# A change to a kernel

A Trainium2 kernel in Tile for eight cores. Each change is traced through the code before it is run; then its result is given, and at the end why.

## The inputs

From the reference program:

~~~python
kernel_name = 'mk_macaron_d1_jaxref_r8_542a7a'
_drawn_inputs = setup_float32
def setup_float32(seed: int=0):
    np.random.seed(seed)
    _w = jnp.asarray
    def _L0_attn_setup():
        import jax, jax.numpy as jnp
        import numpy as np
        B, L, D, H = (4, 128, 128, 16)
        HD = D // H
        MAX_LEN = 128
        SCALE = HD ** 0.5
        def _rel_idx(seq_len):
            r = jnp.arange(seq_len)
            dist = r[None, :] - r[:, None]
            return jnp.clip(dist, -MAX_LEN, MAX_LEN) + MAX_LEN
        key = jax.random.key(0)
        ks = jax.random.split(key, 7)
        sd = 1.0 / np.sqrt(D)
        x = jax.random.normal(ks[0], (B, L, D), dtype=jnp.float32)
        Wq = jax.random.normal(ks[1], (D, D), dtype=jnp.float32) * sd
        Wk = jax.random.normal(ks[2], (D, D), dtype=jnp.float32) * sd
        Wv = jax.random.normal(ks[3], (D, D), dtype=jnp.float32) * sd
        Wo = jax.random.normal(ks[4], (D, D), dtype=jnp.float32) * sd
        pek = jax.random.normal(ks[5], (2 * MAX_LEN + 1, HD), dtype=jnp.float32) / np.sqrt(HD)
        pev = jax.random.normal(ks[6], (2 * MAX_LEN + 1, HD), dtype=jnp.float32) / np.sqrt(HD)
        return {'x': x, 'Wq': Wq, 'Wk': Wk, 'Wv': Wv, 'Wo': Wo, 'pek': pek, 'pev': pev}
    _L0_attn_in = _L0_attn_setup()
    def _L0_ffn_setup():
        import jax, jax.numpy as jnp
        import numpy as np
        B, S, D = (4, 512, 128)
        DD = 4 * D
        N_EXPERTS = 8
        CAPACITY = 1.0
        LN_EPS = 1e-05
        key = jax.random.key(0)
        ks = jax.random.split(key, 8)
        s1 = 1.0 / np.sqrt(D)
        s2 = 1.0 / np.sqrt(DD)
        return {'x': jax.random.normal(ks[0], (B, S, D), jnp.float32), 'gate_w': jax.random.normal(ks[1], (N_EXPERTS, D), jnp.float32) * 0.02, 'ln_w': jnp.ones((D,), jnp.float32), 'ln_b': jnp.zeros((D,), jnp.float32), 'fc1s': jax.random.normal(ks[2], (N_EXPERTS, DD, D), jnp.float32) * s1, 'b1s': jax.random.normal(ks[3], (N_EXPERTS, DD), jnp.float32) * s1, 'fc2s': jax.random.normal(ks[4], (N_EXPERTS, D, DD), jnp.float32) * s2, 'b2s': jax.random.normal(ks[5], (N_EXPERTS, D), jnp.float32) * s2}
    _L0_ffn_in = _L0_ffn_setup()
    _d = {'L0_attn_x': _L0_attn_in['x'], 'L0_attn_Wq': _L0_attn_in['Wq'], 'L0_attn_Wk': _L0_attn_in['Wk'], 'L0_attn_Wv': _L0_attn_in['Wv'], 'L0_attn_Wo': _L0_attn_in['Wo'], 'L0_attn_pek': _L0_attn_in['pek'], 'L0_attn_pev': _L0_attn_in['pev'], 'L0_ffn_gate_w': _L0_ffn_in['gate_w'], 'L0_ffn_ln_w': _L0_ffn_in['ln_w'], 'L0_ffn_ln_b': _L0_ffn_in['ln_b'], 'L0_ffn_fc1s': _L0_ffn_in['fc1s'], 'L0_ffn_b1s': _L0_ffn_in['b1s'], 'L0_ffn_fc2s': _L0_ffn_in['fc2s'], 'L0_ffn_b2s': _L0_ffn_in['b2s']}
    _x0 = _d['L0_attn_x']
    _d['L0_attn_x'] = jax.random.normal(jax.random.fold_in(jax.random.key(0), 1), (16, 256, 128), dtype=_x0.dtype)
    del _x0
    return _d
def setup_float32(seed=0):
    import zlib
    import numpy as np
    out = dict(_drawn_inputs(seed))
    spreads = {'L0_ffn_ln_w': (1.0, 0.6), 'L0_ffn_ln_b': (0.0, 0.8)}
    factors = {'L0_ffn_b1s': 8.0, 'L0_ffn_b2s': 8.0}
    for name, (base, spread) in spreads.items():
        noise = np.random.default_rng([zlib.crc32(name.encode()), seed]).standard_normal(out[name].shape)
        drawn = base * np.exp(spread * noise) if base else spread * noise
        out[name] = jnp.asarray(drawn.astype(out[name].dtype))
    for name, factor in factors.items():
        out[name] = (out[name] * factor).astype(out[name].dtype)
    return out
def setup_inputs():
    return {k: jnp.asarray(v).astype(jnp.bfloat16) for k, v in setup_float32(0).items()}
~~~

## The kernel

This version passes the check below. Parts that the changes do not touch are left out, as marked.

~~~python
import numpy as np
import concourse.bass as bass
from concourse import mybir
F32 = mybir.dt.float32
F16 = mybir.dt.float16
BF = mybir.dt.bfloat16
ACT = mybir.ActivationFunctionType
ALU = mybir.AluOpType
AX = mybir.AxisListType
GROUPS = [list(range(8))]
EPS = 1e-5
ROUNDS = 6
WAYS = 17
STAGE = 3
CORES = ("core_a", "core_b", "hbm")
def input_shard_spec():
    return {
        "L0_attn_x": (CORES, None, None),
        "L0_ffn_fc1s": (CORES, None, None),
        "L0_ffn_fc2s": (CORES, None, None),
    }
class Ctx:
    pass
def bcast(ap, dim, n):
    return ap.unsqueeze(dim).broadcast_to(list(ap.shape[:dim]) + [n] + list(ap.shape[dim:]))
def setup(k):
    nc, tc, cst, stg, ps, ins = k.nc, k.tc, k.cst, k.stg, k.ps, k.ins
    k.x_sb = cst.tile([128, 4, 128], BF, name="x_sb")
    fc1n = stg.tile([128, 4, 128], BF, name="fc1n")
    fc2n = stg.tile([128, 512], BF, name="fc2n")
    gln = stg.tile([10, 128], BF, name="gln")
    b1n = stg.tile([8, 512], BF, name="b1n")
    b2n = stg.tile([8, 128], BF, name="b2n")
    wn = {n: stg.tile([128, 128], BF, name="n" + n) for n in ("Wq", "Wk", "Wv", "Wo")}
    ekn = stg.tile([128, 3, 2, 64], BF, name="ekn")
    k.pvn = pvn = stg.tile([128, 2048], BF, name="pvn")
# ... lines 37 to 46 left out
    tab = nc.dram_tensor("pe_tab", [2, 391, 8], BF)
# ... lines 48 to 51 left out
    k.idb = cst.tile([128, 128], BF, name="idb")
    nc.gpsimd.memset(k.idb[:], 0.0)
    nc.gpsimd.affine_select(k.idb[:], k.idb[:], pattern=[[-1, 128]], compare_op=ALU.not_equal, fill=1.0, base=0, channel_multiplier=1)
    k.idf = cst.tile([128, 128], F32, name="idf")
    nc.gpsimd.memset(k.idf[:], 0.0)
    nc.gpsimd.affine_select(k.idf[:], k.idf[:], pattern=[[-1, 128]], compare_op=ALU.not_equal, fill=1.0, base=0, channel_multiplier=1)
    k.blk = cst.tile([128, 128], F32, name="blk")
    nc.gpsimd.memset(k.blk[:], 1.0)
    bv = k.blk[:].rearrange("p (j s) -> p j s", s=8)
    nc.gpsimd.affine_select(bv, bv, pattern=[[-8, 16], [0, 8]], compare_op=ALU.is_ge, fill=0.0, base=0, channel_multiplier=1)
    nc.gpsimd.affine_select(bv, bv, pattern=[[8, 16], [0, 8]], compare_op=ALU.is_ge, fill=0.0, base=7, channel_multiplier=-1)
    hm = k.blk[:].rearrange("p (h s) -> p h s", s=8)[:, :, 0]
    k.hmr = stg.tile([128, 16], F32, name="hmr")
    nc.gpsimd.memset(k.hmr[:], 1.0)
    nc.gpsimd.affine_select(k.hmr[:], k.hmr[:], pattern=[[8, 16]], compare_op=ALU.is_ge, fill=0.0, base=-120, channel_multiplier=1)
    nc.gpsimd.affine_select(k.hmr[:], k.hmr[:], pattern=[[-8, 16]], compare_op=ALU.is_ge, fill=0.0, base=127, channel_multiplier=-1)
    jint = stg.tile([128, 1], mybir.dt.int32, name="jint")
    nc.gpsimd.iota(jint[:], pattern=[[0, 1]], base=8, channel_multiplier=1)
    k.onesf = cst.tile([128, 1], F32, name="onesf")
    nc.vector.memset(k.onesf[:], 1.0)
    k.mhalf = cst.tile([128, 8], F32, name="mhalf")
    nc.vector.memset(k.mhalf[:], -0.5)
    ones = stg.tile([128, 128], BF, name="ones")
    nc.vector.memset(ones[:], 1.0)
    k.ones1 = cst.tile([1, 128], F32, name="ones1")
    nc.vector.memset(k.ones1[:], 1.0)
    warm = stg.tile([1, 1], F32, name="warm")
    k.warm = warm
    nc.scalar.activation(warm[:], k.ones1[0:1, 0:1], ACT.Exp)
    xTp = ps.tile([128, 4, 128], BF, name="xTp", tag="mid")
    for i in range(4):
        nc.tensor.transpose(xTp[:, i, :], k.x_sb[:, i, :], k.idb[:])
    k.xT0 = cst.tile([128, 4, 128], BF, name="xT0")
    nc.scalar.copy(k.xT0[:], xTp[:])
    w1 = stg.tile([128, 512], BF, name="w1")
    w2 = stg.tile([128, 512], BF, name="w2")
    t1 = ps.tile([128, 4, 128], BF, name="t1", tag="mid")
# ... lines 89 to 91 left out
    gl = cst.tile([128, 10], F32, name="gl")
    k.gwB = cst.tile([128, 8], BF, name="gwB")
    k.gsum = cst.tile([128, 8], F32, name="gsum")
    k.gwT, k.lnT = gl[:, 0:8], gl[:, 8:10]
    def gate_consts():
        tg = ps.tile([128, 10], BF, name="tg", tag="sm")
        nc.tensor.transpose(tg[:], gln[:], k.idb[0:10, 0:10])
        nc.vector.tensor_copy(k.gwB[:], tg[:, 0:8])
        nc.vector.tensor_copy(gl[:], tg[:])
        gs = ps.tile([128, 8], F32, name="gs", tag="sm")
        nc.tensor.matmul(gs[:], lhsT=ones[:], rhs=k.gwB[:], start=True, stop=True)
        nc.vector.tensor_copy(k.gsum[:], gs[:])
    k.gate_consts = gate_consts
    def send1():
        cc, s1 = k.cc, k.sems.pop(0)
        i1 = cc.remote_dma_broadcast_einops(k.W1[:], w1[:], remote_sem=s1, repeat="R p f -> S p R f")
        cc.wait_inc(s1, i1, acquire=[k.W1[:]])
    k.send1 = send1
    def send2():
        t2 = ps.tile([128, 4, 128], BF, name="t2", tag="mid")
        f2 = fc2n[:].rearrange("d (p a) -> d a p", a=4)
        for a in range(4):
            nc.tensor.transpose(t2[:, a, :], f2[:, a, :], k.idb[:])
        nc.scalar.copy(w2[:], t2[:].rearrange("p a f -> p (a f)"))
        cc, s2 = k.cc, k.sems.pop(0)
        i2 = cc.remote_dma_broadcast_einops(k.W2[:], w2[:], remote_sem=s2, repeat="R p f -> S p R f")
        cc.wait_inc(s2, i2, acquire=[k.W2[:]])
    k.send2 = send2
    def tables():
        k.b16 = cst.tile([128, 16], F16, name="b16")
        nc.vector.tensor_copy(k.b16[:], hm)
        nc.vector.tensor_scalar(jint[:], jint[:], 3, None, op0=ALU.logical_shift_right)
        jf = stg.tile([128, 1], F32, name="jf")
        nc.vector.tensor_copy(jf[:], jint[:])
        k.jst = cst.tile([128, ROUNDS], F32, name="jst")
        for r in range(ROUNDS):
            nc.vector.tensor_scalar(k.jst[:, r:r + 1], jf[:], float(WAYS) ** -(r + 1), None, op0=ALU.mult)
    k.tables = tables
    def biases():
        k.b1T = cst.tile([128, 4, 8], F32, name="b1T")
        tb1 = ps.tile([128, 4, 8], BF, name="tb1", tag="mid")
        b1v = b1n[:].rearrange("e (p a) -> e a p", a=4)
        for a in range(4):
            nc.tensor.transpose(tb1[:, a, :], b1v[:, a, :], k.idb[0:8, 0:8])
        nc.vector.tensor_copy(k.b1T[:], tb1[:])
    k.biases = biases
    def tps(dst, src, rows, cols, tag="sm"):
        t = ps.tile([cols, rows], BF, name="tp", tag=tag)
        nc.tensor.transpose(t[:], src, k.idb[0:rows, 0:rows])
        nc.vector.tensor_copy(dst, t[:])
    k.im = stg.tile([32, 4], F32, name="im")
    k.rep = stg.tile([8, 32], BF, name="rep")
    def consts_x():
        nc.vector.tensor_reduce(k.im[:], k.idf[0:32, 0:32].rearrange("p (e i) -> p i e", i=4), axis=AX.X, op=ALU.max)
        nc.vector.tensor_copy(k.rep[:].rearrange("p (e i) -> p e i", i=4), bcast(k.idf[0:8, 0:8], 2, 4))
    k.consts_x = consts_x
    def consts_a():
        b2p = ps.tile([32, 128], F32, name="b2p", tag="sm")
        nc.tensor.matmul(b2p[:], lhsT=k.rep[:], rhs=b2n[:], start=True, stop=True)
        k.b2x = cst.tile([32, 4, 128], BF, name="b2x")
        nc.vector.tensor_tensor(k.b2x[:], bcast(b2p[:], 1, 4), bcast(k.im[:], 2, 128), op=ALU.mult)
    k.consts_a = consts_a
    def qkvo():
        k.WT = cst.tile([128, 4, 128], BF, name="WT")
        t = ps.tile([128, 4, 128], BF, name="tw", tag="sm")
        for j, n in enumerate(("Wq", "Wk", "Wv", "Wo")):
            nc.tensor.transpose(t[:, j, :], wn[n][:], k.idb[:])
        nc.vector.tensor_copy(k.WT[:], t[:])
        k.WqT, k.WkT, k.WvT, k.WoT = [k.WT[:, j, :] for j in range(4)]
    k.consts_q = qkvo
    def consts_m():
        k.mcol = cst.tile([128, 8], F32, name="mcol")
        nc.vector.tensor_reduce(k.mcol[:], hm.rearrange("p (c m) -> p m c", m=8), axis=AX.X, op=ALU.max)
        mr = stg.tile([128, 8], F32, name="mr")
        nc.vector.tensor_reduce(mr[:], k.hmr[:].rearrange("p (c m) -> p m c", m=8), axis=AX.X, op=ALU.max)
        k.mrev = cst.tile([128, 64], F32, name="mrev")
        nc.vector.tensor_copy(k.mrev[:].rearrange("p (q r) -> p q r", r=8), bcast(mr[:], 1, 8))
        k.bm = cst.tile([128, 2], F32, name="bm")
        nc.vector.tensor_reduce(k.bm[:], hm.rearrange("p (r b s) -> p b r s", b=2, s=2), axis=AX.XY, op=ALU.max)
        rbm = stg.tile([128, 8], F32, name="rbm")
        nc.vector.tensor_reduce(rbm[:], hm.rearrange("p (c s) -> p c s", s=2), axis=AX.X, op=ALU.max)
        hs = stg.tile([128, 16], F32, name="hs")
        nc.vector.tensor_reduce(hs[:], k.idf[:].rearrange("p (c h) -> p h c", h=16), axis=AX.X, op=ALU.max)
        k.SelZ = cst.tile([128, 8, 16, 8], BF, name="SelZ")
        k.WqR = cst.tile([128, 16, 8, 8], BF, name="WqR")
        nc.gpsimd.tensor_copy(k.WqR[:], bcast(k.WqT.rearrange("p (h d) -> p h d", d=8), 2, 8))
        hsb = stg.tile([128, 16, 8], BF, name="hsb")
        nc.gpsimd.tensor_copy(hsb[:], bcast(hs[:], 2, 8))
        k.hsb, k.rbm = hsb, rbm
    k.consts_m = consts_m
    def consts_z():
        nc.gpsimd.tensor_tensor(k.SelZ[:].rearrange("p c h d -> p c (h d)"), bcast(k.hsb[:].rearrange("p h d -> p (h d)"), 1, 8), bcast(k.rbm[:], 2, 128), op=ALU.mult)
    k.consts_z = consts_z
    def consts_b(after):
        nc.vector.tensor_copy(pvn[0:1, 0:1], after)
        for c in range(2):
            nc.sync.dma_start(out=ekn[:, :, c, :], in_=bass.AP(tensor=ta.tensor, offset=ta.offset, ap=[[8, 128], [1024, 3], [1, 64]]))
        nc.sync.dma_start(out=pvn[:], in_=bass.AP(tensor=ta.tensor, offset=ta.offset + 391 * 8 + 56, ap=[[8, 128], [1, 2048]]))
        k.wor = stg.tile([128, 8, 8, 16], BF, name="wor")
        nc.gpsimd.tensor_copy(k.wor[:], bcast(wn["Wo"][:].rearrange("o (h d) -> o d h", d=8), 2, 8))
        k.PVS = cst.tile([128, 64, 33], BF, name="PVS")
        nc.gpsimd.memset(k.PVS[:, :, 32:33], 1.0)
        k.V1 = cst.tile([128, 4, 16, 32], BF, name="V1")
        nc.gpsimd.memset(k.V1[:], 0.0)
    k.consts_b = consts_b
    def consts_p():
        nc.gpsimd.tensor_copy(k.PVS[:, :, 0:32], pvn[:].rearrange("p (c m) -> p c m", m=32))
    k.consts_p = consts_p
    def consts_c():
        k.EK = cst.tile([128, 384], BF, name="EK")
        t = ps.tile([128, 3, 128], BF, name="tek", tag="sm")
        for t_ in range(3):
            nc.tensor.transpose(t[:, t_, :], ekn[:, t_].rearrange("p c d -> p (c d)"), k.idb[:])
        nc.vector.tensor_copy(k.EK[:], t[:].rearrange("p t c -> p (t c)"))
    k.consts_c = consts_c
    k.WoZ = cst.tile([128, 8, 128], BF, name="WoZ")
    def consts_d(dq=0):
        t = ps.tile([128, 4, 128], BF, name="tz", tag="sm")
        for j in range(4):
            nc.tensor.transpose(t[:, j, :], k.wor[:, 4 * dq + j].rearrange("o c h -> o (c h)"), k.idb[:])
        nc.vector.tensor_copy(k.WoZ[:, 4 * dq:4 * dq + 4, :], t[:])
    k.consts_d = consts_d
    k.consts_e = lambda: consts_d(1)
def warm(k, n, tag="big"):
    t = k.ps.tile([128, 512], F32, name="warm", tag=tag)
    for _ in range(n):
        k.nc.tensor.matmul(t[:], lhsT=k.idb[:], rhs=k.xT0[:].rearrange("p i t -> p (i t)"), start=True, stop=True, skip_group_check=True)
def stats(k, x, two):
    nc, wk = k.nc, k.wk
    st = wk.tile([128, 4, 6], F32, name="bst", tag="bst")
    mv = wk.tile([128, 4, 2], F32, name="bmv", tag="bmv")
# ... lines 223 to 226 left out
    ve = wk.tile([128, 2, 4], F32, name="ve", tag="ve")
    nc.vector.tensor_scalar(ve[:, 0], mv[:, :, 1], EPS, None, op0=ALU.add)
    n = 1
    if two:
        nc.vector.scalar_tensor_tensor(ve[:, 1], ve[:, 0], EPS, mv[:, :, 1], op0=ALU.mult, op1=ALU.add)
        n = 2
    rs = wk.tile([128, 2, 4], F32, name="rs", tag="rs")
    for a in reversed(range(n)):
        nc.gpsimd.tensor_tensor(rs[:, a], ve[:, a], k.mhalf[:, 0:4], op=ALU.pow)
    return mv, rs
def ffn(k, x, xs, xT, xout, first):
    nc, tc, wk, ps = k.nc, k.tc, k.wk, k.ps
    mv, rs = stats(k, xs, True)
    if not first:
        k.nc.scalar.copy(x[:], xs[:])
    if first:
        k.send1()
        k.gate_consts()
    lg = ps.tile([128, 4, 8], F32, name="lg", tag="sm")
    for i in range(4):
        nc.tensor.matmul(lg[:, i, :], lhsT=xT[:, i, :], rhs=k.gwB[:] if first else k.gwT, start=True, stop=True)
    mg = wk.tile([128, 4, 8], F32, name="mg", tag="mg")
    warm(k, 3 if first else 4)
    nc.vector.tensor_tensor(mg[:], bcast(mv[:, :, 0], 2, 8), bcast(k.gsum[:], 1, 4), op=ALU.mult)
    nc.vector.tensor_tensor(mg[:], lg[:], mg[:], op=ALU.subtract)
    mx = wk.tile([128, 4], F32, name="mx", tag="mx")
    nc.vector.tensor_reduce(mx[:], mg[:], axis=AX.X, op=ALU.max)
    ex = wk.tile([128, 4, 8], F32, name="ex", tag="ex")
    nc.vector.tensor_tensor(ex[:], mg[:], bcast(mx[:], 2, 8), op=ALU.subtract)
    if first:
        k.biases()
        k.send2()
        warm(k, 3)
        k.tables()
    ab = wk.tile([128, 3, 4], F32, name="ab", tag="ab")
    nc.vector.scalar_tensor_tensor(ab[:, 2], mv[:, :, 0], -1.0, rs[:, 1], op0=ALU.mult, op1=ALU.mult)
    yn = wk.tile([128, 4, 128], BF, name="yn", tag="yn")
    tpy = ps.tile([128, 512], BF, name="tpy", tag="mid")
    for i in range(4):
        if i % 2 == 0:
            nc.vector.tensor_scalar(yn[:, i, :], x[:, i, :], mv[:, i, 0:1], rs[:, 1, i:i + 1], op0=ALU.subtract, op1=ALU.mult)
        else:
            nc.scalar.activation(yn[:, i, :], x[:, i, :], ACT.Identity, scale=rs[:, 1, i:i + 1], bias=ab[:, 2, i:i + 1])
    for i in (0, 2, 1, 3):
        nc.tensor.transpose(tpy[:, i * 128:(i + 1) * 128], yn[:, i, :], k.idb[:])
    nc.vector.tensor_tensor(ex[:], ex[:], bcast(rs[:, 0], 2, 8), op=ALU.mult)
    nc.scalar.activation(ex[:], ex[:], ACT.Exp)
    nc.scalar.activation(k.warm[:], k.ones1[0:1, 0:1], ACT.Gelu_apprx_tanh)
    yT = wk.tile([128, 512], BF, name="yT", tag="yT")
    nc.vector.tensor_scalar(yT[:], tpy[:], k.lnT[:, 0:1], k.lnT[:, 1:2], op0=ALU.mult, op1=ALU.add)
    sm = wk.tile([128, 4], F32, name="sm_", tag="sm_")
    nc.vector.tensor_reduce(sm[:], ex[:], axis=AX.X, op=ALU.add)
    nc.vector.reciprocal(sm[:], sm[:])
    p = wk.tile([128, 8, 4], F32, name="p", tag="p")
    nc.vector.tensor_tensor(p[:], ex[:].rearrange("p i e -> p e i"), bcast(sm[:], 1, 8), op=ALU.mult)
    sr = wk.tile([128, 512], F32, name="sr", tag="sr")
    cn = wk.tile([128, ROUNDS], F16, name="cn", tag="cn")
    n = wk.tile([128, ROUNDS], F32, name="n", tag="n")
    ljs = wk.tile([128, ROUNDS], F32, name="ljs", tag="ljs")
    w = wk.tile([128, 8, 4], F32, name="w", tag="w")
    wT = wk.tile([32, 128], BF, name="wT", tag="wT")
    def compare(r):
        jk = wk.tile([128, 512], BF, name="jk", tag="jk")
        nc.vector.tensor_scalar(jk[:], sr[:], th[:, r:r + 1], None, op0=ALU.is_ge, op1=ALU.add, accum_out=cn[:, r:r + 1])
        if r + 1 < ROUNDS:
            nc.vector.tensor_tensor(ljs[:, r:r + 1], lo[:, r:r + 1], k.jst[:, r + 1:r + 2], op=ALU.add)
    def spread():
        nc.sync.dma_start(out=sr[:], in_=bass.AP(tensor=rcv[:, :].tensor, offset=rcv[:, :].offset, ap=[[0, 16], [512, 8], [1, 512]]))
    def count(r):
        step = float(WAYS) ** -(r + 1)
        c = ps.tile([128, 16], F32, name="c", tag="sm")
        nc.tensor.matmul(c[:], lhsT=cn[:, r:r + 1].broadcast_to([128, 128]), rhs=k.b16[:], start=True, stop=True)
        ge = wk.tile([128, 16], F32, name="ge", tag="ge")
        nc.vector.tensor_scalar(ge[:], c[:], 511.5, None, op0=ALU.is_ge, op1=ALU.add, accum_out=n[:, r:r + 1])
        if r + 1 < ROUNDS:
            nc.vector.tensor_scalar(th[:, r + 1:r + 2], n[:, r:r + 1], step, ljs[:, r:r + 1], op0=ALU.mult, op1=ALU.add)
        nc.vector.tensor_scalar(lo[:, r + 1:r + 2], n[:, r:r + 1], step, lo[:, r:r + 1], op0=ALU.mult, op1=ALU.add)
        if r + 1 < ROUNDS:
            compare(r + 1)
        else:
            inc = cc.remote_dma_broadcast_einops(tr[:], lo[0:1, ROUNDS:ROUNDS + 1], remote_sem=st, repeat="R p c -> S p (R c)")
            cc.wait_inc(st, inc, acquire=[tr[:]])
    def weigh():
        tb = ps.tile([128, 8], F32, name="tb", tag="sm")
        nc.tensor.matmul(tb[:], lhsT=k.ones1[:], rhs=tr[:], start=True, stop=True)
        nc.vector.tensor_tensor(w[:], p[:], bcast(tb[:], 2, 4), op=ALU.is_ge)
        nc.vector.tensor_tensor(w[:], w[:], p[:], op=ALU.mult)
    def weigh_t():
        wTp = ps.tile([32, 128], F32, name="wTp", tag="sm")
        nc.tensor.transpose(wTp[:], w[:].rearrange("p e i -> p (e i)"), k.idf[:])
        nc.vector.tensor_copy(wT[:], wTp[:])
    oe = wk.tile([128, 8, 4, 128], BF, name="oe", tag="oe")
    os = wk.tile([128, 8, 4, 128], BF, name="os", tag="os")
    wb = [bcast(w[:, e, :], 2, 128) for e in range(8)]
    hs, hT, o = {}, {}, {}
    def up(u):
        e, f = u // 2, u % 2
        if u:
            h = ps.tile([128, 2, 512], F32, name="h", tag="big")
            hs[u] = [h[:, j, :] for j in range(2)]
        else:
            hs[u] = [ps.tile([128, 512], F32, name="h", tag="mid")[:] for _ in range(2)]
        for j in range(2):
            a = 2 * f + j
            nc.tensor.matmul(hs[u][j], lhsT=k.W1[:, e, 128 * a:128 * a + 128], rhs=yT[:], start=True, stop=True)
    def gelu(u):
        e, f = u // 2, u % 2
        if f == 0:
            hT[e] = wk.tile([128, 4, 512], BF, name="hT", tag="hT", bufs=3)
        for j in range(2):
            a = 2 * f + j
            nc.scalar.activation(hT[e][:, a, :], hs[u][j], ACT.Gelu_apprx_tanh, bias=k.b1T[:, a, e:e + 1])
    def down(u):
        e, f = u // 2, u % 2
        if f == 0:
            o[e] = ps.tile([128, 4, 128], F32, name="o", tag="mid")[:]
        for j in range(2):
            a = 2 * f + j
            for i in range(4):
                nc.tensor.matmul(o[e][:, i, :], lhsT=hT[e][:, a, i * 128:(i + 1) * 128], rhs=k.W2[:, e, 128 * a:128 * a + 128],
                                 start=(a == 0 and i == 0), stop=(a == 3), skip_group_check=True)
    def gather(e):
        nc.tensor.matmul(acc[:], lhsT=k.idb[:], rhs=os[:, e].rearrange("p i d -> p (i d)"), start=False, stop=False, skip_group_check=True)
    at = k.slots[0 if first else 1]
    up(0)
    pTp = ps.tile([32, 128], F32, name="pTp", tag="sm")
    nc.tensor.transpose(pTp[:], p[:].rearrange("p e i -> p (e i)"), k.idf[:])
    pT = wk.tile([32, 128], F32, name="pT", tag="pT")
# ... lines 355 to 358 left out
    cc.wait_inc(sa, inc, acquire=[rcv[:, :]])
    nc.vector.tensor_scalar(ab[:, 0], rs[:, 0], 0.5, 1.0, op0=ALU.mult, op1=ALU.add)
    nc.vector.scalar_tensor_tensor(ab[:, 1], mv[:, :, 0], -0.5, rs[:, 0], op0=ALU.mult, op1=ALU.mult)
    lo = wk.tile([128, ROUNDS + 1], F32, name="lo", tag="lo")
    th = wk.tile([128, ROUNDS + 1], F32, name="th", tag="th")
    nc.vector.memset(lo[:, 0:1], 0.0)
    nc.vector.tensor_copy(th[:, 0:1], k.jst[:, 0:1])
    base = wk.tile([128, 4, 128], F32, name="base", tag="base")
    for i in range(4):
        nc.gpsimd.tensor_scalar(base[:, i, :], x[:, i, :], ab[:, 0, i:i + 1], ab[:, 1, i:i + 1], op0=ALU.mult, op1=ALU.add)
    if first:
        k.consts_b(pT[0:1, 0:1])
    up(1)
    warm(k, 4, "sm")
    for u in range(16):
        gelu(u)
        if u + 2 < 16:
            up(u + 2)
        for ev in at.get(u, ()):
            if ev == "s":
                spread()
            elif ev == "k":
                compare(0)
            elif ev == "w":
                weigh()
                for e in range(5):
                    (nc.gpsimd if e < 2 else nc.vector).tensor_tensor(os[:, e], oe[:, e], wb[e], op=ALU.mult)
            elif ev == "t":
                weigh_t()
            elif isinstance(ev, str):
                getattr(k, "consts_" + ev)()
            else:
                count(ev)
        if u == 15:
            acc = ps.tile([128, 512], F32, name="acc", tag="sm")
            nc.tensor.matmul(acc[:], lhsT=wT[:], rhs=k.b2x[:].rearrange("p i d -> p (i d)"), start=True, stop=False, skip_group_check=True)
            gather(2)
            gather(3)
            gather(0)
        down(u)
        e = u // 2
        if u % 2 and e < 6:
            nc.vector.tensor_copy(oe[:, e], o[e])
        if u == (14 if first else 13):
            nc.vector.tensor_tensor(os[:, 6], o[6], wb[6], op=ALU.mult)
    for e in (5,):
        for i in range(4):
            nc.scalar.activation(os[:, e, i], oe[:, e, i], ACT.Copy, scale=w[:, e, i:i + 1])
    if first:
        nc.scalar.activation(k.warm[:], hT[7][0:1, 3, 0:1], ACT.Exp)
    for e in (4, 6, 1, 5):
        gather(e)
    for t in range(2):
        nc.vector.tensor_tensor(os[:, 7, 2 * t:2 * t + 2], o[7][:, 2 * t:2 * t + 2], wb[7][:, 2 * t:2 * t + 2], op=ALU.mult)
        nc.tensor.matmul(acc[:, 256 * t:256 * t + 256], lhsT=k.idb[:], rhs=os[:, 7, 2 * t:2 * t + 2].rearrange("p i d -> p (i d)"), start=False, stop=True, skip_group_check=True)
    av = acc[:].rearrange("p (i d) -> p i d", i=4)
    for t in range(2):
        nc.vector.scalar_tensor_tensor(xout[:, 2 * t:2 * t + 2], av[:, 2 * t:2 * t + 2], 0.5, base[:, 2 * t:2 * t + 2], op0=ALU.mult, op1=ALU.add)
def attention(k, x, x2T):
    nc, wk, ps = k.nc, k.wk, k.ps
    mv, rs = stats(k, x, False)
    x1p = ps.tile([128, 4, 128], F32, name="x1p", tag="sm")
    for i in range(4):
        nc.tensor.transpose(x1p[:, i, :], x[:, i, :], k.idf[:])
    x1T = wk.tile([128, 4, 128], F32, name="x1T", tag="x1T")
    nc.scalar.copy(x1T[:], x1p[:])
    warm(k, 6)
    nb = wk.tile([128, 4], F32, name="nb", tag="nb")
    nc.vector.scalar_tensor_tensor(nb[:], mv[:, :, 0], -1.0, rs[:, 0], op0=ALU.mult, op1=ALU.mult)
    xb = wk.tile([128, 4, 128], BF, name="xb", tag="yn")
    for i in range(4):
        if i % 2 == 0:
            nc.vector.tensor_scalar(xb[:, i, :], x[:, i, :], mv[:, i, 0:1], rs[:, 0, i:i + 1], op0=ALU.subtract, op1=ALU.mult)
        else:
            nc.scalar.activation(xb[:, i, :], x[:, i, :], ACT.Identity, scale=rs[:, 0, i:i + 1], bias=nb[:, i:i + 1])
    tpx = ps.tile([128, 4, 128], BF, name="tpa", tag="sm")
    for i in (0, 2, 1, 3):
        nc.tensor.transpose(tpx[:, i, :], xb[:, i, :], k.idb[:])
    xT = wk.tile([128, 512], BF, name="xT", tag="yT")
# ... lines 438 to 442 left out
    qp = ps.tile([128, 2, 256], F32, name="qp", tag="sm")
    QT = wk.tile([128, 2, 256], BF, name="QT", tag="QT")
    KT = wk.tile([128, 2, 256], BF, name="KT", tag="KT")
# ... lines 446 to 448 left out
    QX = wk.tile([128, 256, 2, 8], BF, name="QX", tag="QX")
    xu = xT[:].rearrange("d (b u q) -> d u q b", b=2, u=4)
    gq = {}
    def qx_mm(u):
        if u == 0:
            t = ps.tile([128, 8, 64, 2], F32, name="gq", tag="big")
            gq[u] = [t[:, 0:4], t[:, 4:8]]
        else:
            gq[u] = [ps.tile([128, 4, 64, 2], F32, name="gq", tag="mid")[:] for _ in range(2)]
        for h in range(8):
            for c in range(2):
                nc.tensor.matmul(gq[u][h // 4][64 * c:64 * c + 64, h % 4], lhsT=k.WqR[:, 8 * c + h].rearrange("p r d -> p (r d)"), rhs=xu[:, u],
                                 start=True, stop=True, skip_group_check=True, tile_position=(0, 64 * c))
    def qx(u, hh):
        dst = QX[:, 64 * u:64 * u + 64, :, 4 * hh:4 * hh + 4].rearrange("p q b h -> p h q b")
        nc.vector.tensor_tensor(dst, gq[u][hh], bcast(bcast(k.mrev[:], 1, 4), 3, 2), op=ALU.mult)
    QH = k.QH[:].rearrange("p (f h b q) -> p f h b q", f=2, h=8, b=2)
    def head(f, h, eng):
        src = QT[:, f].rearrange("p (b q) -> p b q", b=2)
        if eng == "v":
            nc.vector.tensor_scalar(QH[:, f, h], src, k.mcol[:, h:h + 1], None, op0=ALU.mult)
        elif eng == "p":
            nc.gpsimd.tensor_tensor(QH[:, f, h], src, bcast(bcast(k.mcol[:, h:h + 1], 1, 2)[:, :, 0], 2, 128), op=ALU.mult)
        else:
            nc.scalar.activation(QH[:, f, h], src, ACT.Copy, scale=k.mcol[:, h:h + 1])
    qx_mm(0)
    kp = ps.tile([128, 2, 256], F32, name="kp", tag="sm")
# ... lines 476 to 490 left out
    P = {}
    for half in range(2):
        for kt in range(half + 1):
            P[half, kt] = wk.tile([128, 128, 32], BF, name="P%d%d" % (half, kt), tag="P", bufs=3)
    units = [(u, kt, t) for u in range(4) for kt in reversed(range(u // 2 + 1)) for t in range(2)]
    Ss = {}
    def scores(n):
        u, kt, t = units[n]
        q0 = 64 * u + 32 * t
        Ss[n] = S = ps.tile([128, 2, 512], F32, name="S", tag="big")
        Sc = S[:].rearrange("p c (q b h) -> p c b q h", b=2, h=8)
        for b in range(2):
            for c in range(2):
                nc.tensor.matmul(Sc[:, c, b], lhsT=KTv[64 * c:64 * c + 64, kt, b],
                                 rhs=QH[64 * c:64 * c + 64, u // 2, :, b, q0 % 128:q0 % 128 + 32].rearrange("p h q -> p q h"),
                                 start=(b == 0), stop=False, skip_group_check=True, tile_position=(64 * c, 0))
        for j in range(4):
            q = q0 + 8 * j
            w0 = 128 * kt - q + 255
            for c in range(2):
                nc.tensor.matmul(S[:, c, 128 * j:128 * j + 128], lhsT=k.EK[64 * c:64 * c + 64, w0:w0 + 128],
                                 rhs=QX[64 * c:64 * c + 64, q:q + 8].rearrange("p q b h -> p (q b h)"), start=False, stop=True,
                                 skip_group_check=True, tile_position=(64 * c, 0))
    def exps(n):
        u, kt, t = units[n]
        half = u // 2
        qh = 64 * (u % 2) + 32 * t
        Pt = P[half, kt][:, qh:qh + 32, :]
        nc.scalar.activation(Pt.rearrange("p q (b c h) -> p c (q b) h", b=2, c=2), Ss[n][:].rearrange("p c (x h) -> p c x h", h=8), ACT.Exp, scale=float(8.0 ** -0.5))
        if kt == half:
            nc.gpsimd.affine_select(Pt, Pt, pattern=[[1, 32], [0, 32]], compare_op=ALU.is_ge, fill=0.0, base=qh, channel_multiplier=-1)
    OT = wk.tile([128, 2, 256], BF, name="OT", tag="OT")
    Rl = wk.tile([128, 8, 8, 2, 8], BF, name="Rl", tag="Rl")
    rrm = wk.tile([128, 8, 2, 8], F32, name="rrm", tag="rrm")
    rr = wk.tile([128, 64], F32, name="rr", tag="rr")
    rh = wk.tile([128, 2, 64], BF, name="rh", tag="rh")
    R, Rs, O, rc, rcs = {}, {}, {}, {}, {}
    def relv(u, a, kts=None):
        half = u // 2
        kts = range(half, -1, -1) if kts is None else kts
        if (u, a) not in R:
            R[u, a] = ps.tile([128, 8, 33], F32, name="R", tag="mid")
        for j in range(8):
            q4 = 16 * u + 8 * a + j
            q1 = q4 % 32
            for kt in kts:
                nc.tensor.matmul(R[u, a][:, j, :], lhsT=P[half, kt][:, 4 * q1:4 * q1 + 4, :].rearrange("p r c -> p (r c)"),
                                 rhs=k.PVS[:, 63 - q4 + 32 * kt, :], start=(j == 0 and kt == half), stop=(kt == 0), skip_group_check=True)
    def relv_rec(u, check=None):
        sl = slice(16 * u, 16 * u + 16)
        for a in range(2):
            nc.vector.reciprocal(rr[:, 16 * u + 8 * a:16 * u + 8 * a + 8], R[u, a][:, :, 32])
        c = check() if check else None
        nc.vector.tensor_copy(rh[:, 0, sl], rr[:, sl])
        nc.vector.tensor_tensor(rh[:, 1, sl], rr[:, sl], rh[:, 0, sl], op=ALU.subtract)
        return c
    def relv_mul(u, a):
        s8 = slice(16 * u + 8 * a, 16 * u + 8 * a + 8)
        src, eng = R[u, a], nc.vector
        if (u, a) in Rs:
            src, eng = Rs[u, a], nc.gpsimd
        eng.tensor_tensor(rrm[:, 2 * u + a], bcast(rr[:, s8], 1, 2), bcast(k.bm[:], 2, 8), op=ALU.mult)
        for r in range(4):
            pr = slice(32 * r, 32 * r + 32)
            v = src[pr, :, 8 * (3 - r):8 * (3 - r) + 8].rearrange("p q m -> p m q")
            eng.tensor_tensor(Rl[pr, 2 * u + a], bcast(v, 2, 2), bcast(rrm[pr, 2 * u + a], 1, 8), op=ALU.mult)
    def relv_copy(u, a):
        Rs[u, a] = wk.tile([128, 8, 33], F32, name="Rs", tag="Rs", bufs=2)
        nc.scalar.copy(Rs[u, a][:], R[u, a][:])
    def relv_out(u):
        relv_rec(u)
        relv_mul(u, 0)
        relv_mul(u, 1)
    def content(half, kts=None, bs=range(2)):
        if half not in O:
            O[half] = ps.tile([128, 2, 128], F32, name="O", tag="sm")
        for kt in (range(half, -1, -1) if kts is None else kts):
            for b in bs:
                for h in range(4):
                    for g in range(4):
                        nc.tensor.matmul(O[half][32 * g:32 * g + 32, b, :], lhsT=k.V1[:, 2 * b + kt, 4 * g + h, :], rhs=P[half, kt][:, :, 16 * b + 4 * g + h],
                                         start=(b == 0 and h == 0 and kt == half), stop=(h == 3 and kt == 0), skip_group_check=True, tile_position=(0, 32 * g))
    def content_rec(half, b):
        if half not in rc:
            rc[half] = ps.tile([128, 2, 32, 4], F32, name="rc", tag="sm")
        for r in range(4):
            for t in range(2):
                nc.tensor.matmul(rc[half][:, b, :, r], lhsT=k.SelZ[:, 2 * r + b].rearrange("p h d -> p (h d)"), rhs=rh[:, t, 32 * half:32 * half + 32],
                                 start=(t == 0), stop=(t == 1), skip_group_check=True)
    def content_rcs(half, eng):
        rcs[half] = wk.tile([128, 2, 128], F32, name="rcs", tag="rcs", bufs=2)
        eng(rcs[half][:], rc[half][:].rearrange("p b q r -> p b (q r)"))
    def content_out(half):
        nc.vector.tensor_tensor(OT[:, :, 128 * half:128 * half + 128], O[half][:], rcs[half][:], op=ALU.mult)
    def values():
        vp = ps.tile([128, 4, 128], F32, name="vp", tag="sm")
        for t in range(4):
            nc.tensor.matmul(vp[:, t, :], lhsT=xT[:, 128 * t:128 * t + 128], rhs=k.WvT, start=True, stop=True)
        vv = vp[:].rearrange("p t (g h d) -> p t g h d", g=4, h=4)
        V4 = k.V1[:].rearrange("p t (g h) m -> p t g h m", h=4)
        for h in range(4):
            nc.vector.tensor_copy(V4[:, :, :, h, 8 * h:8 * h + 8], vv[:, :, :, h, :])
    def heads1():
        for h in range(8):
            head(1, h, "p" if h < 2 else "v")
    after = {
        1: [lambda: qx(1, 0), lambda: qx(1, 1), lambda: qx_mm(2), heads1, lambda: qx(2, 0), lambda: qx(2, 1)],
        4: [lambda: qx_mm(3), lambda: qx(3, 0), lambda: qx(3, 1)],
        5: [values],
        6: [lambda: relv(0, 0), lambda: relv(0, 1), lambda: relv_out(0)],
        7: [lambda: content(0, bs=range(1))],
        8: [lambda: content(0, bs=range(1, 2))],
        9: [lambda: relv(1, 0), lambda: relv(1, 1), lambda: relv_out(1)],
        10: [lambda: relv(2, 0), lambda: content_rec(0, 0), lambda: relv(2, 1), lambda: relv_copy(2, 1), lambda: relv_out(2), lambda: content_rec(0, 1), lambda: content_rcs(0, nc.vector.tensor_copy), lambda: content_out(0)],
        11: [lambda: content(1, [1]), lambda: relv(3, 1, [1]), lambda: relv(3, 0, [1])],
    }
    scores(0)
    scores(1)
    for f in after[1]:
        f()
    for n in range(12):
        exps(n)
        if n == 10:
            relv(3, 0, [0])
        if n + 2 < 12:
            scores(n + 2)
            for f in after.get(n + 2, ()):
                f()
    relv(3, 1, [0])
    def check():
        ok = wk.tile([128, 2, 64], BF, name="ok", tag="ok")
        oks = wk.tile([128, 2], F32, name="oks", tag="oks")
        nc.vector.tensor_scalar(ok[:, 0], rr[:], 2.0 ** -100, None, op0=ALU.is_ge, op1=ALU.add, accum_out=oks[:, 0:1])
        nc.vector.tensor_scalar(ok[:, 1], rr[:], 2.0 ** 60, None, op0=ALU.is_le, op1=ALU.add, accum_out=oks[:, 1:2])
        return oks
    oks = relv_rec(3, check)
    relv_copy(3, 1)
    content(1, [0], range(1))
    bad = wk.tile([1, 2], F32, name="bad", tag="bad")
    k.flag = wk.tile([1, 1], mybir.dt.int32, name="flag", tag="flag")
    okp = ps.tile([1, 2], F32, name="okp", tag="big")
    nc.tensor.matmul(okp[:], lhsT=k.onesf[:], rhs=oks[:], start=True, stop=True)
    content(1, [0], range(1, 2))
    nc.vector.tensor_scalar(bad[:], okp[:], 8191.5, None, op0=ALU.is_lt)
    nc.vector.tensor_tensor(k.flag[:], bad[:, 0:1], bad[:, 1:2], op=ALU.add)
    for b in range(2):
        content_rec(1, b)
    content_rcs(1, nc.scalar.copy)
    guarded(k, xT, OT, O[1], rcs[1], rr, Rl, [R[3, 0], Rs[3, 1]])
    relv_mul(3, 1)
    content_out(1)
    relv_mul(3, 0)
    warm(k, 2)
    OTv = OT[:].rearrange("p b (q r) -> p r b q", r=4)
    ys = [ps.tile([128, 2, 512], F32, name="y", tag="big") for _ in range(2)]
# ... lines 646 to 652 left out
    xo = ps.tile([128, 4, 128], F32, name="xo", tag="sm")
# ... lines 654 to 658 left out
def guarded(k, xT, OT, O1, rc, rr, Rl, Rs):
    nc, tc, wk, ps = k.nc, k.tc, k.wk, k.ps
    qkv = nc.dram_tensor("sl_qkv", [3, 256, 256], BF)
    oT = nc.dram_tensor("sl_o", [256, 256], BF)
    sk = nc.dram_tensor("sl_s", [2, 128, 512], F32)
    pk = nc.dram_tensor("sl_p", [2, 128, 512], BF)
    ska, pka = sk[:, :, :], pk[:, :, :]
    bad = nc.values_load(k.flag[:], min_val=0, max_val=2)
    with tc.If(bad > 0):
        zero = wk.tile([128, 512], BF, name="zero", tag="zero")
        nc.vector.memset(zero[:], 0.0)
        for h in range(2):
            nc.sync.dma_start(out=pk[h], in_=zero[:])
        for t, W in enumerate((k.WqT, k.WkT, k.WvT)):
            pr = ps.tile([128, 512], F32, name="pr", tag="big")
            nc.tensor.matmul(pr[:], lhsT=W, rhs=xT[:], start=True, stop=True)
            sb = wk.tile([128, 2, 256], BF, name="sb", tag="sb", bufs=2)
            nc.vector.tensor_copy(sb[:], pr[:].rearrange("p (b q) -> p b q", b=2))
            nc.sync.dma_start(out=qkv[t].rearrange("(b p) q -> p b q", b=2), in_=sb[:])
        with tc.For_i(0, 32, 1) as i:
            t3 = wk.tile([8, 3, 256], BF, name="t3", tag="t3")
            nc.sync.dma_start(out=t3[:], in_=qkv[:, bass.ds(i * 8, 8), :].rearrange("t d q -> d t q"))
            vt = ps.tile([128, 2, 8], BF, name="vt", tag="big")
            for kt in range(2):
                nc.tensor.transpose(vt[:, kt], t3[:, 2, 128 * kt:128 * kt + 128], k.idb[0:8, 0:8])
            vk = wk.tile([128, 2, 8], BF, name="vk", tag="vk")
            nc.vector.tensor_copy(vk[:], vt[:])
            os = wk.tile([8, 256], BF, name="os8", tag="os8")
            for f in range(2):
                S = ps.tile([128, 2, 256], F32, name="S2", tag="big")
                q8 = t3[:, 0, 128 * f:128 * f + 128]
                nc.tensor.matmul(S[:, 0], lhsT=q8, rhs=k.EK[0:8, 7:263], start=True, stop=True, skip_group_check=True)
                nc.tensor.matmul(S[:, 1], lhsT=q8, rhs=t3[:, 1, :], start=True, stop=True, skip_group_check=True)
                rl = wk.tile([128, 512], F32, name="rl", tag="rl")
                nc.vector.memset(rl[:, 256:512], 0.0)
                nc.vector.tensor_copy(rl[:, 0:256], S[:, 0])
                nc.sync.dma_start(out=sk[f], in_=rl[:])
                sc = wk.tile([128, 256], F32, name="sc", tag="sc")
                nc.sync.dma_start(out=sc[:], in_=bass.AP(tensor=ska.tensor, offset=ska.offset + 65536 * f + 255 - 128 * f, ap=[[511, 128], [1, 256]]))
                nc.vector.tensor_tensor(sc[:], sc[:], S[:, 1], op=ALU.add)
                nc.gpsimd.affine_select(sc[:], sc[:], pattern=[[-1, 256]], compare_op=ALU.is_ge, fill=-1e37, base=128 * f, channel_multiplier=1)
                mx = wk.tile([128, 4], F32, name="mx2", tag="mx2")
                nc.vector.tensor_reduce(mx[:, 0:1], sc[:], axis=AX.X, op=ALU.max)
                nc.vector.tensor_scalar(sc[:], sc[:], mx[:, 0:1], None, op0=ALU.subtract)
                p = wk.tile([128, 256], F32, name="p2", tag="p2")
                nc.scalar.activation(p[:], sc[:], ACT.Exp, scale=float(8.0 ** -0.5), accum_out=mx[:, 1:2])
                nc.vector.reciprocal(mx[:, 2:3], mx[:, 1:2])
                pb = wk.tile([128, 256], BF, name="pb", tag="pb")
                nc.vector.tensor_scalar(pb[:], p[:], mx[:, 2:3], None, op0=ALU.mult)
                nc.sync.dma_start(out=bass.AP(tensor=pka.tensor, offset=pka.offset + 65536 * f + 255 - 128 * f, ap=[[511, 128], [1, 256]]), in_=pb[:])
                pj = wk.tile([128, 256], BF, name="pj", tag="pj")
                nc.sync.dma_start(out=pj[:], in_=pk[f, :, 0:256])
                pt = ps.tile([128, 4, 128], BF, name="pt", tag="big")
                for j in range(2):
                    nc.tensor.transpose(pt[:, j], pb[:, 128 * j:128 * j + 128], k.idb[:])
                    nc.tensor.transpose(pt[:, 2 + j], pj[:, 128 * j:128 * j + 128], k.idb[:])
                pts = wk.tile([128, 4, 128], BF, name="pts", tag="pts")
                nc.vector.tensor_copy(pts[:], pt[:])
                o = ps.tile([8, 128], F32, name="o8", tag="big")
                for j, lt in enumerate((vk[:, 0], vk[:, 1], k.pvn[:, 0:8], k.pvn[:, 1024:1032])):
                    nc.tensor.matmul(o[:], lhsT=lt, rhs=pts[:, j], start=(j == 0), stop=(j == 3))
                nc.vector.tensor_copy(os[:, 128 * f:128 * f + 128], o[:])
            nc.sync.dma_start(out=oT[bass.ds(i * 8, 8), :], in_=os[:])
        ot = wk.tile([128, 2, 256], BF, name="ot", tag="ot")
        nc.sync.dma_start(out=ot[:], in_=oT[:, :].rearrange("(b p) q -> p b q", b=2))
        nc.vector.tensor_copy(OT[:, :, 0:128], ot[:, :, 0:128])
        nc.vector.tensor_copy(O1[:], ot[:, :, 128:256])
        nc.vector.memset(rc[:], 1.0)
        nc.vector.memset(rr[:], 0.0)
        nc.vector.memset(Rl[:], 0.0)
        for R in Rs:
            nc.vector.memset(R[:], 0.0)
def kernel(tc, ins, outs):
    nc = tc.nc
    k = Ctx()
    k.nc, k.tc, k.ins = nc, tc, ins
    with (
        tc.tile_pool(name="cst", bufs=1) as cst,
        tc.tile_pool(name="stg", bufs=1) as stg,
        tc.tile_pool(name="wk", bufs=1) as wk,
        tc.tile_pool(name="ps", bufs=2, space=bass.MemoryType.PSUM) as ps,
    ):
        k.cst, k.stg, k.wk, k.ps = cst, stg, wk, ps
        k.W1 = cst.tile([128, 8, 512], BF, name="W1")
        k.W2 = cst.tile([128, 8, 512], BF, name="W2")
        k.rcv = [nc.dram_tensor("rcv%d" % t, [8, 512], F32) for t in range(2)]
        k.tr = [cst.tile([1, 8], F32, name="tr%d" % t) for t in range(2)]
        every = [cst.tile([128, 8, 256], BF, name="every%d" % t) for t in range(2)]
        x1 = cst.tile([128, 4, 128], F32, name="x1")
        x2 = cst.tile([128, 4, 128], F32, name="x2")
        x2T = cst.tile([128, 4, 128], F32, name="x2T")
        x3 = cst.tile([128, 4, 128], BF, name="x3")
        k.QH = cst.tile([128, 4096], BF, name="QH")
        outsb = [k.W1[:], k.W2[:], every[0][:], every[1][:]] + [t[:, :] for t in k.rcv + k.tr]
        ET = mybir.EngineType
        four = {ET.Pool, ET.PE, ET.DVE, ET.Activation}
        k.slots = [
            {0: ["s"], 1: ["q"], 2: ["m"], 4: ["k"], 5: [0, "p"], 6: [1], 7: ["c", "x"], 8: [2], 9: [3], 10: ["d", "z", "a"], 11: [4], 12: [5], 13: ["e"], 14: ["w"], 15: ["t"]},
            {0: ["s"], 3: ["k"], 4: [0], 5: [1], 7: [2], 8: [3], 10: [4], 11: [5], 13: ["w"], 14: ["t"]},
        ]
        with tc.collective(replica_groups=GROUPS, shared_outs=outsb, sems=8) as cc, tc.manual_schedule(engines=four):
            k.cc, k.sems = cc, list(cc.sems)
            setup(k)
            ffn(k, k.x_sb, k.x_sb, k.xT0, x1, True)
            if STAGE >= 2:
                xo = attention(k, x1, x2T)
                if STAGE == 2:
                    nc.scalar.copy(x2[:], xo[:])
            if STAGE >= 3:
                ffn(k, x2, xo, x2T, x3, False)
            else:
                nc.vector.tensor_copy(x3[:], (x1 if STAGE == 1 else x2)[:])
            sf = k.sems[-2:]
            for t in range(2):
# ... lines 773 to 775 left out
        for t in range(2):
            of = bass.AP(tensor=oa.tensor, offset=oa.offset + 256 * t, ap=[[512, 128], [65536, 8], [1, 256]])
            for q in range(2):
                (nc.sync if q % 2 else nc.scalar).dma_start(out=of[:, 4 * q:4 * q + 4], in_=every[t][:, 4 * q:4 * q + 4])
~~~

## The check

Each version is built for the chip and then run in the instruction-level simulator with its race detector on. The run must end, and the outputs must be finite and agree with the reference within bounds. A version can fail by a data race, a semaphore race, a deadlock, NaN or inf, wrong values, a read of memory that it has not written, or a refusal by the build. The simulator fills memory that was never written with NaN and refuses most reads of bytes that still belong to an earlier tile. Tile gives a tile its slot at its first write; tiles of one tag take their slots in the order in which the code first writes them, while other ready work may be reordered; a deadlock over slots is found when the kernel is built. The race detector takes semaphore waits and drains, with what follows from them, as order. Queue order serves between TensorE's matmuls and transposes, except in the row-tile case below; on another engine it does not order a compute instruction's write after an earlier compute instruction's read, whatever the distance. It also counts as data races, when nothing orders them, two engines on one PSUM bank and 32-partition quadrant, reads included; two matmuls from different row tiles of one tiling mode into one bank and quadrant; and two Pool instructions in which different Q7 cores both read or both write the same 16 partitions, the cores being counted from each operand's start partition. A wait on an engine's compute instruction covers its earlier compute instructions. Most reads of SBUF or PSUM bytes last written under another tensor's name are refused, padding included.

## Change 1, to the kernel above

~~~diff
--- before.py
+++ after.py
@@ -381,10 +381,12 @@
                 compare(0)
             elif ev == "w":
                 weigh()
-                for e in range(5):
+                for e in range(3):
                     (nc.gpsimd if e < 2 else nc.vector).tensor_tensor(os[:, e], oe[:, e], wb[e], op=ALU.mult)
             elif ev == "t":
                 weigh_t()
+                for e in (3, 4):
+                    nc.vector.tensor_tensor(os[:, e], oe[:, e], wb[e], op=ALU.mult)
             elif isinstance(ev, str):
                 getattr(k, "consts_" + ev)()
             else:
@@ -399,7 +401,7 @@
         e = u // 2
         if u % 2 and e < 6:
             nc.vector.tensor_copy(oe[:, e], o[e])
-        if u == (14 if first else 13):
+        if u == 14:
             nc.vector.tensor_tensor(os[:, 6], o[6], wb[6], op=ALU.mult)
     for e in (5,):
         for i in range(4):
@@ -548,14 +550,14 @@
         s8 = slice(16 * u + 8 * a, 16 * u + 8 * a + 8)
         src, eng = R[u, a], nc.vector
         if (u, a) in Rs:
-            src, eng = Rs[u, a], nc.gpsimd
+            src, eng = Rs[u, a], nc.gpsimd if a else nc.vector
         eng.tensor_tensor(rrm[:, 2 * u + a], bcast(rr[:, s8], 1, 2), bcast(k.bm[:], 2, 8), op=ALU.mult)
         for r in range(4):
             pr = slice(32 * r, 32 * r + 32)
             v = src[pr, :, 8 * (3 - r):8 * (3 - r) + 8].rearrange("p q m -> p m q")
             eng.tensor_tensor(Rl[pr, 2 * u + a], bcast(v, 2, 2), bcast(rrm[pr, 2 * u + a], 1, 8), op=ALU.mult)
     def relv_copy(u, a):
-        Rs[u, a] = wk.tile([128, 8, 33], F32, name="Rs", tag="Rs", bufs=2)
+        Rs[u, a] = wk.tile([128, 8, 33], F32, name="Rs", tag="Rs", bufs=4)
         nc.scalar.copy(Rs[u, a][:], R[u, a][:])
     def relv_out(u):
         relv_rec(u)
@@ -563,7 +565,7 @@
         relv_mul(u, 1)
     def content(half, kts=None, bs=range(2)):
         if half not in O:
-            O[half] = ps.tile([128, 2, 128], F32, name="O", tag="sm")
+            O[half] = ps.tile([128, 2, 128], F32, name="O", tag="big" if half else "sm")
         for kt in (range(half, -1, -1) if kts is None else kts):
             for b in bs:
                 for h in range(4):
@@ -601,8 +603,7 @@
         7: [lambda: content(0, bs=range(1))],
         8: [lambda: content(0, bs=range(1, 2))],
         9: [lambda: relv(1, 0), lambda: relv(1, 1), lambda: relv_out(1)],
-        10: [lambda: relv(2, 0), lambda: content_rec(0, 0), lambda: relv(2, 1), lambda: relv_copy(2, 1), lambda: relv_out(2), lambda: content_rec(0, 1), lambda: content_rcs(0, nc.vector.tensor_copy), lambda: content_out(0)],
-        11: [lambda: content(1, [1]), lambda: relv(3, 1, [1]), lambda: relv(3, 0, [1])],
+        11: [lambda: content_rec(0, 0), lambda: content_rec(0, 1), lambda: relv(2, 0), lambda: relv(2, 1), lambda: relv_rec(2)],
     }
     scores(0)
     scores(1)
@@ -610,13 +611,19 @@
         f()
     for n in range(12):
         exps(n)
-        if n == 10:
-            relv(3, 0, [0])
         if n + 2 < 12:
             scores(n + 2)
             for f in after.get(n + 2, ()):
                 f()
-    relv(3, 1, [0])
+    relv_copy(2, 0)
+    relv_copy(2, 1)
+    content_rcs(0, nc.vector.tensor_copy)
+    relv_mul(2, 0)
+    relv_mul(2, 1)
+    content(1, [1])
+    relv(3, 0)
+    relv(3, 1)
+    content_out(0)
     def check():
         ok = wk.tile([128, 2, 64], BF, name="ok", tag="ok")
         oks = wk.tile([128, 2], F32, name="oks", tag="oks")
@@ -753,7 +760,7 @@
         ET = mybir.EngineType
         four = {ET.Pool, ET.PE, ET.DVE, ET.Activation}
         k.slots = [
-            {0: ["s"], 1: ["q"], 2: ["m"], 4: ["k"], 5: [0, "p"], 6: [1], 7: ["c", "x"], 8: [2], 9: [3], 10: ["d", "z", "a"], 11: [4], 12: [5], 13: ["e"], 14: ["w"], 15: ["t"]},
+            {0: ["s"], 1: ["q", "x"], 2: ["m"], 3: ["a"], 4: ["k", "d"], 5: [0, "p"], 6: [1], 7: ["c", "e"], 8: [2], 9: [3], 10: ["z"], 11: [4], 12: [5], 14: ["w"], 15: ["t"]},
             {0: ["s"], 3: ["k"], 4: [0], 5: [1], 7: [2], 8: [3], 10: [4], 11: [5], 13: ["w"], 14: ["t"]},
         ]
         with tc.collective(replica_groups=GROUPS, shared_outs=outsb, sems=8) as cc, tc.manual_schedule(engines=four):
~~~

### Trace

1. The hunks in order.
 - Events: "w" writes `os` 0..2; `os` 3 and 4 move to "t" on the vector queue.
 - `os[:, 6]` is written at u == 14 in both ffn calls; it reads `o[6]`, PSUM tag "mid".
 - `relv_mul`: a copied `Rs` is read by Pool for a=1 and by Vector for a=0.
 - `Rs` goes from 2 to 4 slots.
 - `O[1]` goes from tag "sm" to "big".
 - `after`: entries 10 and 11 become one entry at 11 with `content_rec(0, *)`, `relv(2, *)` and `relv_rec(2)`.
 - After the loop come two copies, `content_rcs(0)`, the muls, `content(1, [1])`, `relv(3, *)` and `content_out(0)`.
 - `k.slots[0]`: x to 1, a to 3, d to 4, e to 7; z stays at 10.

2. Are all `os` parts written before their gathers? First ffn: "w" at u=14 gives 0, 1 (Pool) and 2 (Vector). "t" at u=15 gives `weigh_t`, then 3 and 4. The `if u == 15` block with `gather(2)`, `gather(3)`, `gather(0)` follows the events in the same trip. Part 4 is gathered after the loop. In the second ffn "t" is at 14, earlier still. Sources: `oe[:, 3]` is copied at u=7 and `oe[:, 4]` at u=9. Part 5 is on Scalar, 6 at u=14, 7 at the end. All eight are covered.

3. Can the later read of `o[6]` starve "mid"? In the second ffn `o[6]` is first written at u=12 and complete after `down(13)`. `o[7]` is first written at u=14 and needs a slot: `o[5]` was freed by the `oe` copy at u=11. Two slots hold `o[6]` and `o[7]`. `wb[6]` needs `weigh` at 13. At "t", PE's `wTp` transpose waits for `w` only, and `acc` finds "sm" free once the `wT` copy is done. Nothing on Vector waits for a later PE instruction. No cycle.

4. New constant order. "x" at 1 uses `k.idf` (setup) and writes `im` and `rep`. "a" at 3 reads both, plus `b2n`; its load is among the left-out lines, but "a" read it before too. `b2p` is one PSUM input against SBUF `im`, legal. "d" at 4 and "e" at 7 read `k.wor`, written in `consts_b`, called before the u loop, with Pool's copy ahead of the PVS and V1 memsets. `WoZ` halves 0..3 and 4..7 are both written before attention.

5. Can "d" at 4 deadlock against the wait for the gathered `rcv`? Event "k" puts `compare(0)` on Vector, waiting for `sr`; the `tz` evacuation stands behind it. The exchange is issued before the u loop and `spread` at u=0, so neither needs PE work after u=4. "sm" holds `tz` in one slot; `b2p` was read by Vector at u=3. Then `count(0)` at 5 takes the other. "c" and "e" at 7 each occupy one slot till a Vector copy. A wait, not a loop.

6. Attention loop data. Units 4..7 fill `P[1,1]` and `P[1,0]` for queries 0..63; 8..11 fill 64..127. Entry 11 runs in trip n=9, after `exps(9)`. `relv(2, 0)` has q4 = 32..39, q1 = 0..7, rows 0..31; `relv(2, 1)` rows 32..63. Both were written by exps 4..7. `content_rec(0, *)` reads `rh[:, t, 0:32]`, written by `relv_rec(0)` and `relv_rec(1)` at entries 6 and 9. `SelZ` comes from "z". Every read has its writer earlier.

7. "mid" slots. `R[1, *]` is last read by `relv_mul(1, *)` at entry 9, so `R[2,0]` and `R[2,1]` take both slots. `relv_rec(2)` reads them on Vector, and the two `relv_copy(2, *)` on Scalar are queued after `exps(11)`. `relv(3, 0)` and `relv(3, 1)` then need those slots. PE waits for Scalar, Scalar waits for `scores(11)`, which PE issued earlier. `relv_mul(2, *)` reads `Rs`, not `R`, because both keys are in `Rs` by then. Vector and Scalar reading one R tile is a same-tile pair that Tile orders.

8. "sm" slots. `O[0]` from entry 7, `rc[0]` from entry 11: two. With `O[1]` moved, nothing else asks for "sm" until `rc[1]`. It follows `content_rcs(0)`, which frees `rc[0]`. `content_out(0)` precedes `check` on Vector, and its PE inputs are finished by then. `xo` comes later still.

9. "big" slots. `S(10)` is freed by `exps(10)` and taken by `O[1]`; `okp` takes the other after `exps(11)`. Question: `O[1]` stays live through `guarded`, so do `pr`, `vt`, `S2`, `pt`, `o8` fit in one slot? Each `pr` is copied to `sb` before the next. `vt` is read by `vk`; `S2` is last read by the `sc` add, before `pt`; `pt` by `pts` before `o8`; `o8` by the `os` copy before the next `S2`. Never two live. Slots come from a free pool, so one free slot serves. After it `content_out(1)` frees `O[1]`; `warm` and the first `y` need one slot and the second `y` the other. The `y` matmuls are left out, but none of these Vector reads waits on them. No deadlock.

10. Accumulation. `content(1, [1])` starts with b=0, h=0, kt=1 in each 32g quadrant; the Trainium skill's PSUM page says such a start clears the bits of the whole bank in that quadrant, so b=1 columns overwrite first and add later. The kt=0 parts follow with start false. `O[1]` is 1 KiB in one bank, alone in its slot, and its four column tiles write disjoint quadrants. `relv(3, 0)` now does kt=1, 0 per j: j=0 kt=1 clears, each later j overwrites at kt=1 and adds at kt=0. Same sums as the old order.

11. Engines of `relv_mul(2, *)`. For a=0, Vector reads `Rs` and `rrm` both from partition 32r: same quadrant, as the Trainium skill's VectorE page asks. For a=1, Pool operands are SBUF only. Pool writes `rrm[:, 5]` over 128 partitions, then reads 32-row slices through other cores; the read-after-write dependency gets a wait, which covers earlier Pool work. The four slices touch disjoint partitions of `Rs`, `rrm` and `Rl`. The next Pool mul, (3, 1), uses column 7 and another `Rs` tile, and it too reads `rr` and `bm` from partition 0.

12. `rr` columns: u = 0, 1, 2, 3 are all filled before `check`. `guarded` rewrites `OT[:, :, 0:128]`, `Rl` and `rr` after `content_out(0)` and `relv_mul(2, *)` in the code, so it still overrides them. `Rs` growth is two tiles of 1,056 bytes, small; three of four slots are used.

13. Nothing found fails. The riskiest new access is `O[1]` in "big" across `guarded` beside that block's tiles; it is closed by each of those being evacuated before the next is written and by `content_out(1)` before the `y` tiles. What remains is left-out code around `ys` and unseen builder behaviour. The forecast is a pass.

Verdict before the run: it passes the check (chance of passing: 84 in 100).

### Result

The version deadlocked.

~~~text
concourse.bass_interp.DeadlockException: Deadlock detected!
Tile vt_1399 (needed by I-1385, BassTileLoopBlock from kernel.py::685) is waiting for a slot of tag 'big' of pool 'ps' (bufs=2); only 1 of that tag's slots is held (by O_1216), but this control-flow block can't start until as many are free as its body uses.
If the tiles on a line above must be live at the same time, raise bufs= for their tag or give some of them another tag.
Core 0, ins I-1481, InstDMACopy from kernel.py::730 deadlocked waiting for instruction I-1479, InstDMACopy from kernel.py::728 to complete in instruction I-1481
Core 0, ins I-1482, InstTensorCopy from kernel.py::731 deadlocked waiting for instruction I-1481, InstDMACopy from kernel.py::730 to complete in instruction I-1482
Core 0, ins I-1482, InstTensorCopy from kernel.py::731 deadlocked waiting for instruction I-1385, BassTileLoopBlock from kernel.py::685 to start in instruction I-1482
Core 0, ins I-1483, InstTensorCopy from kernel.py::732 deadlocked waiting for instruction I-1481, InstDMACopy from kernel.py::730 to complete in instruction I-1483
Core 0, ins I-1483, InstTensorCopy from kernel.py::732 deadlocked waiting for instruction I-1482, InstTensorCopy from kernel.py::731 to start in instruction I-1483
Core 0, ins I-1484, InstMemset from kernel.py::733 deadlocked waiting for instruction I-1483, InstTensorCopy from kernel.py::732 to start in instruction I-1484
Core 0, ins I-1485, InstMemset from kernel.py::734 deadlocked waiting for instruction I-1484, InstMemset from kernel.py::733 to start in instruction I-1485
Core 0, ins I-1486, InstMemset from kernel.py::735 deadlocked waiting for instruction I-1485, InstMemset from kernel.py::734 to start in instruction I-1486
Core 0, ins I-1487, InstMemset from kernel.py::737 deadlocked waiting for instruction I-1486, InstMemset from kernel.py::735 to start in instruction I-1487
Core 0, ins I-1488, InstMemset from kernel.py::737 deadlocked waiting for instruction I-1487, InstMems
~~~

## Trying a fix

The message says loop block I-1385 needs two free "big" slots (vt_1399 lacks one; bufs=2) while O_1216 holds one; its last line is cut. The `For_i` body in `guarded` uses tag "big" for `vt`, `S2`, `pt` and `o8`, and this control-flow block starts only with as many slots free as its body uses. `O[1]` is written before `guarded`, rewritten there by `O1`, and freed by `content_out(1)` after it. Step 9's one-slot count is wrong here. The tag change in `content` set this off. `O[1]` needs a slot outside "big". "mid" still holds `R[3, 0]` across the block; "sm" has `rc[0]`'s slot once `content_rcs(0)` has read it. No tile allocated in `guarded` uses "sm" or "mid", so no second place has the slip.

~~~diff
--- before.py
+++ after.py
@@ -566,5 +566,5 @@
     def content(half, kts=None, bs=range(2)):
         if half not in O:
-            O[half] = ps.tile([128, 2, 128], F32, name="O", tag="big" if half else "sm")
+            O[half] = ps.tile([128, 2, 128], F32, name="O", tag="sm")
         for kt in (range(half, -1, -1) if kts is None else kts):
             for b in bs:
~~~

After `okp` is read, both "big" slots are free for the loop. In "sm" the first writes run `O[0]`, `rc[0]`, `O[1]`, `rc[1]`, `xo`: `content_rcs(0)` precedes `content(1, [1])`, and `content_out(0)` frees `O[0]` before `rc[1]` is written, without needing later PE work. PSUM size is unchanged. The remaining risk is a fault in the moved constants or `relv` order that the deadlock hid; the slot orders recounted show none, so a pass is likely. Chance of passing: 88 in 100.

The patched version passed the check.

The run confirms that returning `O[1]` to "sm" removes the deadlock, and that the rest of change 1 passes with it; the patched version was not run on a chip. It cures the fault by undoing that one line. What it gives up is `O[1]`'s separate tag: `O[1]` again shares the two "sm" slots, so its first write waits for `content_rcs(0)` and `rc[1]` for `content_out(0)`. The printed code shows no other place that needs mending.

## Why change 1 failed

The deciding rule is in the message: this control-flow block "can't start until as many are free as its body uses". Its body's demand, not its own peak of live tiles, sets the count; that this demand is two follows from the message, since one of the two slots was free and that was not enough. Before the change `O[1]` was in "sm", and "big" was free once `exps` had read the scores and `bad` had read `okp`.

On a chip. The build stops while the instructions are being ordered, so no program exists and nothing reaches a chip.

The trace in hindsight. Step 9 went wrong. It asked the right question, whether `O[1]` living through `guarded` leaves room, and closed it with "Slots come from a free pool, so one free slot serves." That applied tile-by-tile liveness to a loop block, with no line or rule to show that a block may start with fewer free slots than its body uses.

The printed code gave the warning: four tiles inside `tc.For_i` name "big", the pool has `bufs=2`, and `O1` is written after the loop. The count of tiles live at one time was right but did not decide the case.

Step 13 repeated the closure, naming the right place and clearing it. The slot orders of steps 7 and 8 agree with the printed lines. Step 8's order in "sm" also has room for `O[1]` between `rc[0]` and `rc[1]`, as the patched version shows.

To carry over. When a change moves a long-lived tile to another tag, check each control-flow block inside its lifetime: if the block's body uses that tag for tiles first written inside it only, as this loop does, all the slots the body uses must be free before it starts, even when its own tiles are never live together.
